# A change to a kernel

A Trainium2 kernel in raw Bass. Each change is traced through the code before it is run; then its result is given, and at the end why.

## The inputs

From the reference program:

~~~python
kernel_name = 'mk_adaln_attn_ffn_d1_seqx_r8_e214e0'
~~~

The reference program's inputs, by name, type and shape:

~~~text
x: float32 [8, 128, 512]
itok_B_0_7: int32 [8]
itok_B_0_23: int32 [8]
L0_cond_W: float32 [512, 512]
L0_cond_Wr: float32 [8, 512]
L0_cond_A: float32 [8, 16, 512]
L0_cond_B: float32 [8, 512, 16]
L0_attn_up_w: float32 [128, 512]
L0_attn_gate_w: float32 [128, 512]
L0_attn_local_point: float32 [128]
L0_attn_local_approx_output: float32 [512, 128]
L0_attn_fuse_weight: float32 [512, 128, 6]
L0_attn_discount_factor: float32 [6]
L0_attn_ffn_gate_w: float32 [1248, 512]
L0_attn_ffn_up_w: float32 [1248, 512]
L0_attn_ffn_down_w: float32 [512, 1248]
L0_cond2_W: float32 [512, 512]
L0_cond2_b: float32 [512]
L0_cond2_lora_As: float32 [32, 512, 16]
L0_cond2_lora_Bs: float32 [32, 16, 512]
L0_ffn_w1: float32 [1376, 512]
L0_ffn_w3: float32 [1376, 512]
L0_ffn_w2: float32 [512, 1376]
L0_ffn_lora_A1: float32 [16, 512]
L0_ffn_lora_B1: float32 [1376, 16]
L0_ffn_lora_A3: float32 [16, 512]
L0_ffn_lora_B3: float32 [1376, 16]
L0_ffn_lora_A2: float32 [16, 1376]
L0_ffn_lora_B2: float32 [512, 16]
~~~

## The kernel

This version passes the check below. Parts that the changes do not touch are left out, as marked.

~~~python
from contextlib import ExitStack
import concourse.bass as bass
from concourse import mybir
ALU = mybir.AluOpType
ACT = mybir.ActivationFunctionType
AX = mybir.AxisListType
F32 = mybir.dt.float32
F32R = mybir.dt.float32r
I32 = mybir.dt.int32
BF16 = mybir.dt.bfloat16
P = 128
BATCH, SEQ, D = 8, 128, 512
# ... lines 13 to 21 left out
F1, F2 = 1248, 1376
# ... lines 23 to 35 left out
KS = 96
# ... lines 37 to 60 left out
F2 = 14
# ... lines 62 to 64 left out
SLOT = [p % RING for p in range(P_FFN)]
P_ONE, P_TWO, BLOCK_PIECES = {}, {}, []
for _q in range(F2):
    for _n in range(2):
        (P_ONE, P_TWO)[_n][_q] = len(SLOT)
# ... lines 70 to 78 left out
for _q in range(F2, len(BLOCKS)):
    if _q == F2 + 2:
        P_PASS = len(SLOT)
        SLOT += [4, 5]
    P_ONE[_q], P_TWO[_q] = len(SLOT), len(SLOT) + 1
# ... lines 84 to 92 left out
RAWS = {"A11": (0, 3840), "A21": (256, 3584), "A12": (512, 3328), "A22": (768, 3072)}
SUM_AT = (1024, 2048)
SUMS = {"S1": 0, "S3": 256, "S4": 512, "S2": 768}
OPERAND = {"A11": (0, 1536), "A12": (256, 1280), "A22": (512, 1024),
           "S1": (768, 0), "S3": (1024, 256), "S4": (1280, 512), "S2": (1536, 768)}
# ... lines 98 to 119 left out
for _what in ([("chunk", 0), ("chunk", 1)] + [("block", F2 + _k) for _k in range(3)] + [("piece", P_PASS), ("piece", P_PASS + 1)]
              + [("block", _q) for _q in range(F2 + 3, END + 1)] + [("piece", P_END)]):
    MERGE[_what] = len(MERGE)
MERGED = {("chunk", 0): 1, ("chunk", 1): 2, ("block", F2): 3, ("block", F2 + 1): 4,
          ("piece", P_PASS): 5, ("piece", P_PASS + 1): 6, ("piece", P_END): 7}
# ... lines 125 to 128 left out
def build(nc, x, ids_b, slot_ids, small, pieces, parts, lora_a, lora_b, stk_up, out):
    with ExitStack() as ctx:
        def sb(name, shape, dt=F32):
            return ctx.enter_context(nc.sbuf_tensor(name, shape, dt))
        def sem(name):
            return ctx.enter_context(nc.semaphore(name))
# ... lines 135 to 147 left out
        raw = sb("raw", [P, 8, N])
# ... lines 149 to 151 left out
        S2 = sb("S2", [KS, 4 * D], F32R)
# ... lines 153 to 174 left out
        raw_flat = raw[:].rearrange("p a n -> p (a n)")
# ... lines 176 to 220 left out
        order_done = sem("order_done")
        approx_done = sem("approx_done")
        p1_done, p2_done, p3_done, p4_done = sem("p1_done"), sem("p2_done"), sem("p3_done"), sem("p4_done")
        p5_done, p6_done, p7_done = sem("p5_done"), sem("p6_done"), sem("p7_done")
        classic_done = sem("classic_done")
        pass_done = sem("pass_done")
        down1_done, down2_done = sem("down1_done"), sem("down2_done")
        merge_done = sem("merge_done")
        hi_first = sem("hi_first")
        stacked_low = sem("stacked_low")
        hi_w = sem("hi_w")
        hi_x = sem("hi_x")
        hi_wr = sem("hi_wr")
        hi_low = sem("hi_low")
        hi_base = sem("hi_base")
        hi_term = sem("hi_term")
        hi_t = sem("hi_t")
        hi_g = sem("hi_g")
        silu = [sem("silu0"), sem("silu1")]
        copied_ab, copied_bc, copied_e = sem("copied_ab"), sem("copied_bc"), sem("copied_e")
        hi_x1 = sem("hi_x1")
        hi_lora = sem("hi_lora")
        hi_su = sem("hi_su")
        coef_done = sem("coef_done")
        logits_copied = sem("logits_copied")
        exp_done = sem("exp_done")
        gates_copied = sem("gates_copied")
        abs_done = sem("abs_done")
        wr_ready = sem("wr_ready")
        lang_done = sem("lang_done")
        slots_ok = sem("slots_ok")
        first_ready = sem("first_ready")
        w_ready = sem("w_ready")
        x_ready = sem("x_ready")
        low_mul = sem("low_mul")
        low_ready = sem("low_ready")
        base_ready = sem("base_ready")
        logits_read = sem("logits_read")
        gap_done = sem("gap_done")
        gates_done = sem("gates_done")
        delta_done = sem("delta_done")
        term_mul = sem("term_mul")
        term_ready = sem("term_ready")
        res_added = sem("res_added")
        t_made = sem("t_made")
        t_ready = sem("t_ready")
        sums_done = sem("sums_done")
        added_b, added_d = sem("added_b"), sem("added_d")
        g_mul = [sem("g_mul0"), sem("g_mul1")]
        g_ready = sem("g_ready")
        pass_added = sem("pass_added")
        g_summed = sem("g_summed")
        out_a, out_b, out_c, out_d = sem("out_a"), sem("out_b"), sem("out_c"), sem("out_d")
        x1_done = sem("x1_done")
        x1_ready = sem("x1_ready")
        lora_ready = sem("lora_ready")
        su_ready = sem("su_ready")
        merged = sem("merged")
# ... lines 279 to 284 stand in the diff
            k = (0, 1, 6, 7, 2, 3)[SLOT[p]]
            return raw[:, k, :]
        def raw_count(p):
# ... lines 288 to 293 stand in the diff
            return 2 * h + m + 1 if m < 2 else 2 * m + h + 1
        def a2_part(h, part):
            return A2S[:, h, :].rearrange("p (k a b r) -> p k a b r", k=KC, a=2, b=TILES)[:, :, part]
        def a2_raw(h):
            return (ga_raw[:, h * KC * KB:(h + 1) * KC * KB]
                    .rearrange("p (b k r) -> p k b r", k=KC, b=TILES))
        def unit(s, c):
            return C1 * s + c
        def side(q):
            return BLOCKS[q][0]
        def is_up(q):
            return BLOCKS[q][1] == "u"
        def number(q):
            return BLOCKS[q][2]
        def chunk_of(q):
# ... lines 309 to 314 stand in the diff
            return (q + side(q)) % 2
        def sum_region(q):
            a = SUM_AT[q % 2]
            return raw_flat[:, a:a + 1024]
        def merge_region(q):
            a = 3072 * (q % 2)
            return raw_flat[:, a:a + 1024]
        def merged_by_dma(q):
            return q - F2 - 1
        def a_free(q):
            return (silu[0], unit(*chunk_of(q)) + 1) if is_up(q) else (out_a, outputs(q))
        def b_free(q):
            return (silu[1], unit(*chunk_of(q)) + 1) if is_up(q) else (out_b, outputs(q))
        def c_free(q):
            return (g_mul[0], unit(*chunk_of(q)) + 1) if is_up(q) else (out_c, outputs(q))
        def a_wait(q):
            return {0: (res_added, 3), 1: (res_added, 5), F2: (silu[1], unit(1, 0) + 1), F2 + 1: (silu[0], unit(1, 1) + 1),
                    F2 + 2: (pass_added, 2), F2 + 3: (pass_added, 6)}.get(q) or a_free(q - 2)
        def b_wait(q):
            return {0: (res_added, 4), 1: (res_added, 6), F2: (g_mul[1], unit(1, 0) + 1), F2 + 1: (g_mul[0], unit(1, 1) + 1),
                    F2 + 2: (pass_added, 3), F2 + 3: (pass_added, 7)}.get(q) or b_free(q - 2)
        def c_wait(q):
            return {0: (res_added, 2), F2: (g_mul[1], unit(1, 1) + 1), F2 + 2: (pass_added, 8)}.get(q) or c_free(q - 1)
        def e_wait(q):
            return {0: (res_added, 1), F2: (silu[1], unit(1, 1) + 1), F2 + 2: (pass_added, 5)}.get(q) or (copied_e, q)
        def bank_a(q):
            return PB[BANK_A[side(q)][q % 2]]
        def bank_b(q):
            return PB[BANK_B[side(q)][q % 2]]
        def bank_c(q):
            return PB[BANK_C[side(q)]]
        def bank_e(q):
            return PB[BANK_E[side(q)]]
        def g_op(s, c, op):
            return G[:, 2 * op + (c // 2 + s) % 2]
        def g_ops(s, c, op, step, part):
            a = 2 * op + (c // 2 + s) % 2
            return G[:, a:a + 2 * step + 1:2 * step, part, :]
        def g_pair(c, part):
            return G[:, 1 + 2 * c:3 + 2 * c, part, :]
        def g_of(c, h):
            return G[:, 1 + 2 * c + h]
        def tail_g(s, c, h):
            return G[:, ((1, 7), (3, 5))[c - TAIL[s]][h]]
        def tail_w(j):
            return wu_at(2 * N * j)
        block = ctx.enter_context(nc.Block())
        @block.sync
        def _(sp):
            for kind, h, c in FIRST:
                if kind == "x":
                    sp.dma_start(X[:, h, c, :], x[h, c]).then_inc(x_in[h][c], 16)
                else:
                    sp.dma_start(raw_slot(P_CW + c), pieces[P_CW + c]).then_inc(raw_in[SLOT[P_CW + c]], 16)
            for p in range(RING, PIECES):
                k, q = BLOCK_PIECES[p - P_FFN] if P_FFN <= p < P_S13 else (None, None)
                if k == 1:
# ... lines 372 to 378 stand in the diff
                else:
                    sp.dma_start(raw_slot(p), pieces[p]).then_inc(raw_in[SLOT[p]], 16)
            for n, (h, c, cols, _) in enumerate(OUTPUTS):
                sp.wait_ge(out_ready, n + 1)
                sp.dma_start(out[h, c, :, cols], X[:, h, c, cols]).then_inc(out_done, 16)
            sp.wait_ge(out_done, 16 * len(OUTPUTS))
        @block.gpsimd
        def _(pool):
            pool.dma_start(sm[:], small).then_inc(small_in, 16)
            pool.dma_start(idb[:], ids_b).then_inc(ids_in, 16)
            pool.dma_start(slot_i[:], slot_ids).then_inc(slots_in, 16)
            pool.wait_ge(slots_ok, 1)
            for b in range(BATCH):
                s = pool.value_load(slot_ok[0:1, b:b + 1], min_val=0, max_val=SLOTS - 1)
                pool.dma_start(ga_raw[:, b * KC * RANK:(b + 1) * KC * RANK], lora_a[s]).then_inc(lora_a_in, 16)
            pool.dma_start(su_raw[:], stk_up[0]).then_inc(su_in, 16)
            def sums_by_dma(q):
                k, n, at = q % 2, q // 2 + 1, SUM_AT[q % 2]
                pool.wait_ge(sum_in[k], 16 * n)
                pool.dma_start(raw_flat[:, at:at + 768], parts[q][:, 1024:1792], accum_op=ALU.add).then_inc(sum_two[k], 16)
            for q in range(F2):
                sums_by_dma(q)
            pool.wait_ge(g_ready, G_SPLIT[0, TAIL[0] - 1, "T4"])
            for b in range(BATCH):
                s = pool.value_load(slot_ok[0:1, b:b + 1], min_val=0, max_val=SLOTS - 1)
                for row in (b % TILES * RANK, KB + b % TILES * RANK):
                    pool.dma_start(gb_raw[row:row + RANK, b // TILES, :], lora_b[s]).then_inc(lora_b_in, 16)
# ... lines 406 to 411 stand in the diff
                pool.wait_ge(delta_out, merged_by_dma(q))
                pool.dma_start(merge_region(q), delta[:], accum_op=ALU.add).then_inc(merged_in, 16)
            for q in range(1, 4):
                su_load(q)
            for q in range(F2 + 2, END + 1):
                if q == F2 + 4:
                    su_load(4)
# ... lines 419 to 424 stand in the diff
                return nc.scalar.activation(o, i, ACT.Copy)
            def x_hi(h, c):
                act.wait_ge(x_in[h][c], 16)
                copy(XS[h][c][:, 0, :], X[:, h, c, :]).then_inc(hi_x, 1)
            def w_hi(p, dst):
                act.wait_ge(raw_in[SLOT[p]], raw_count(p))
                copy(dst[:, 0, :], raw_slot(p)).then_inc(hi_w, 1)
            def gate_low(h):
                act.wait_ge(low_mul, h + 1)
                copy(GATED[h][:, 0, :], T[:, 2 + h, :]).then_inc(hi_low, 1)
            def base_hi(h, c):
                act.wait_ge(base_done, KC * h + c + 1)
                hi = copy(H[h][c][:, 0, :], PB[BASE1[h][c]][:])
                if h == 0:
                    hi = copy(HF[:, 0, c, :], PB[BASE1[h][c]][:])
                hi.then_inc(hi_base, 1)
            act.wait_ge(warm_ready, 1)
            nc.scalar.activation(unused[:], warm[:, 0:1], ACT.Exp)
            for kind, h, c in FIRST:
                if kind == "x":
                    x_hi(h, c)
                elif c:
                    w_hi(P_CW + c, CW[c])
                else:
                    act.wait_ge(raw_in[P_CW], raw_count(P_CW))
                    copy(CW[0][:, 0, 0:P], raw_slot(P_CW)[:, 0:P]).then_inc(hi_first, 1)
                    copy(CW[0][:, 0, P:], raw_slot(P_CW)[:, P:]).then_inc(hi_w, 1)
                    act.wait_ge(small_in, 16)
                    copy(WR[:, :, 0, :], sm[:, S_WR:S_WR + KC * EXPERTS].rearrange("p (k e) -> p k e", k=KC)).then_inc(hi_wr, 1)
            w_hi(P_CA, CA)
            w_hi(P_CB, CB)
            nc.scalar.activation(coef[:], sm[:, S_DISC:S_DISC + ORDERS], ACT.Exp, scale=-1.0).then_inc(coef_done, 1)
            for h in range(HALVES):
                act.wait_ge(logits_t_done, h + 1)
                copy(LT[:, h, :], PB[LOGITS[h]][0:2 * EXPERTS, :]).then_inc(logits_copied, 1)
            act.wait_ge(gap_done, 1)
            nc.scalar.activation(col[:, 5, :], col[:, 4, :], ACT.Exp).then_inc(exp_done, 1)
            for h in range(HALVES):
                act.wait_ge(gates_t_done, h + 1)
                copy(T[:, h, :], PB[GATEST[h]][:]).then_inc(gates_copied, 1)
            for h in range(HALVES):
                gate_low(h)
            for c in range(KC):
                base_hi(0, c)
            w_hi(P_UP, UPW)
            w_hi(P_GATE, GATEW)
            act.wait_ge(coef_done, 1)
            for m in range(ORDERS + 1):
                p = P_AP + m
                act.wait_ge(raw_in[SLOT[p]], raw_count(p))
                scale = coef[:, m - 1:m] if m else 1.0
                nc.scalar.activation(APW[m][:, 0, :], raw_slot(p), ACT.Copy, scale=scale).then_inc(hi_w, 1)
            def term_hi(h, m):
                if m == 0:
                    act.wait_ge(upgate_done, 2 * h + 1)
                    src = PB[UPB[h]][:]
                else:
# ... lines 482 to 498 left out
            def part1_hi(q, free, n):
                act.wait_ge(free, n)
                p, k = P_ONE[q], q % 2
                if q < F2:
                    act.wait_ge(raw_in[SLOT[p]], raw_count(p))
                elif q < F2 + 2:
                    act.wait_ge(merged, MERGED["block", q])
                else:
                    act.wait_ge(merged_in, 16 * merged_by_dma(q))
                copy(WU[:, w_set(q), 0, PART1[k]], raw_flat[:, RAW1[k]]).then_inc(hi_w, 1)
            def part2_hi(q):
                p, k = P_TWO[q], q % 2
# ... lines 511 to 513 left out
                else:
                    act.wait_ge(sums_done, q - F2 + 1)
                copy(WU[:, w_set(q), 0, PART2[k]], raw_flat[:, RAW2[k]]).then_inc(hi_w, 1)
            def delta_hi(q):
                n = merged_by_dma(q)
                if n == 1:
                    act.wait_ge(lora_ready, HALVES)
                else:
                    act.wait_ge(merged_in, 16 * (n - 1))
                act.wait_ge(merge_done, MERGE["block", q] + 1)
# ... lines 524 to 534 left out
            def s2_hi(k):
                act.wait_ge(raw_in[SLOT[P_S2 + k]], raw_count(P_S2 + k))
                copy(S2[:, k * D:(k + 1) * D], raw_slot(P_S2 + k)[0:KS]).then_inc(hi_w, 1)
# ... lines 538 to 632 left out
            def pass_hi(j):
                act.wait_ge(merged, MERGED["piece", P_PASS + j])
                copy(DW[:, j, 0, :], raw_slot(P_PASS + j)).then_inc(hi_w, 1)
            def end_hi():
                act.wait_ge(p4_done, END)
                act.wait_ge(merged, MERGED["piece", P_END])
                copy(tail_w(0)[:, 0, :], raw_slot(P_END)).then_inc(hi_w, 1)
            def su_hi(q):
                act.wait_ge(su_in, 16 * (q + 1))
                if q:
                    act.wait_ge(merge_done, MERGE[("chunk", 1) if q == 1 else ("block", POS[1, 2 * q - 1])] + 1)
# ... lines 644 to 687 left out
            def classic_hi(c, k):
                at = 3072 * c
                k = k if c == 0 else 1 - k
                copy(WU[:, 1 - c, 0, k * N:(k + 1) * N], raw_flat[:, at + k * N:at + (k + 1) * N]).then_inc(hi_w, 1)
# ... lines 692 to 698 left out
            act.wait_ge(merged, MERGED["chunk", 0])
# ... lines 700 to 707 left out
            act.wait_ge(merged, MERGED["chunk", 1])
# ... lines 709 to 745 left out
        @block.vector
        def _(dve):
# ... lines 748 to 758 left out
            def w_lo(p, dst):
                dve.wait_ge(hi_w, p + 1)
                lo(dst[:, 1, :], raw_slot(p), dst[:, 0, :]).then_inc(w_ready, 1)
# ... lines 762 to 773 left out
            def route():
                dve.wait_ge(logits_done, 1)
                ps = PB[LOGITST][:, 0:BATCH * 2 * EXPERTS].rearrange("p (t a e) -> p t a e", t=BATCH, a=2)
                step(V.scalar_tensor_tensor(lg2[:], lang[:], LANG_BIAS, ps[:, :, 0, :], ALU.mult, ALU.add))
                V.tensor_tensor(lg[:], ps[:, :, 1, :], lg2[:], ALU.add).then_inc(logits_read, 1)
                dve.wait_ge(logits_read, 1)
                first_max(lg[:], 0, 1, one1[:])
                step(V.scalar_tensor_tensor(lg2[:], one1[:], -BIG, lg[:], ALU.mult, ALU.add))
                first_max(lg2[:], 2, 3, one2[:])
                V.tensor_tensor(col[:, 4, :], col[:, 2, :], col[:, 0, :], ALU.subtract).then_inc(gap_done, 1)
            def gates():
                dve.wait_ge(exp_done, 1)
                step(V.tensor_scalar(col[:, 6, :], col[:, 5, :], 1.0, 1.0 / SCALING, ALU.add, ALU.mult))
# ... lines 787 to 790 left out
                step(V.tensor_tensor(one1[:], one1[:], one2[:], ALU.add))
# ... lines 792 to 805 left out
            for kind, h, c in FIRST:
# ... lines 807 to 810 left out
                else:
# ... lines 812 to 814 left out
                    lo(CW[0][:, 1, P:], raw_slot(P_CW)[:, P:], CW[0][:, 0, P:]).then_inc(w_ready, 1)
# ... lines 816 to 833 left out
            step(V.tensor_scalar(slot_f[:, 1, :], slot_f[:, 0, :], 0.0, float(SLOTS), ALU.is_lt, ALU.mult))
            step(V.tensor_tensor(slot_f[:, 2, :], slot_f[:, 0, :], slot_f[:, 1, :], ALU.add))
            V.tensor_scalar(slot_ok[:], slot_f[:, 2, :], 0.0, SLOTS - 1.0, ALU.max, ALU.min).then_inc(slots_ok, 1)
            w_lo(P_UP, UPW)
            w_lo(P_GATE, GATEW)
            dve.wait_ge(coef_done, 1)
            for m in range(ORDERS + 1):
                p = P_AP + m
                dve.wait_ge(hi_w, p + 1)
                if m == 0:
                    lo(APW[m][:, 1, :], raw_slot(p), APW[m][:, 0, :]).then_inc(w_ready, 1)
                else:
                    V.scalar_tensor_tensor(APW[m][:, 1, :], raw_slot(p), coef[:, m - 1:m], f32(APW[m][:, 0, :]),
                                           ALU.mult, ALU.subtract).then_inc(w_ready, 1)
            def term(h, m):
                q = T[:, 4 + 2 * h + m % 2, :]
                if m == 1:
                    a, b = PB[UPB[h]][:], T[:, h, :]
                else:
                    a, b = T[:, 4 + 2 * h + (m - 1) % 2, :], T[:, 2 + h if m == 5 else h, :]
                    dve.wait_ge(term_mul, term_count(h, m - 1))
                V.tensor_tensor(q, a, b, ALU.mult).then_inc(term_mul, 1)
            def term_lo(h, m):
                dve.wait_ge(hi_term, split_count(h, m))
                src = T[:, 4 + 2 * h + m % 2, :] if m else PB[UPB[h]][:]
                lo(TERM[h][m][:, 1, :], src, TERM[h][m][:, 0, :]).then_inc(term_ready, 1)
            for h in range(HALVES):
                term_lo(h, 0)
                if h == 0:
                    for c in range(KC):
                        base_lo(1, c)
                dve.wait_ge(upgate_done, 2 * h + 2)
                V.tensor_scalar(T[:, h, :], PB[GATEB[h]][:], small_col(S_LP), None, ALU.subtract).then_inc(delta_done, 1)
                dve.wait_ge(delta_done, 2 * h + 1)
                term(h, 1)
                dve.wait_ge(abs_done, h + 1)
                V.scalar_tensor_tensor(T[:, 2 + h, :], T[:, 2 + h, :], THD, T[:, h, :], ALU.is_le,
                                       ALU.mult).then_inc(delta_done, 1)
                term_lo(h, 1)
            for m in range(2, ORDERS + 1):
                for h in range(HALVES):
                    if m == 5:
                        dve.wait_ge(delta_done, 2 * h + 2)
                    term(h, m)
                for h in range(HALVES):
                    term_lo(h, m)
            def t_add(dst, a, b):
                V.tensor_tensor(dst, a, b, ALU.subtract).then_inc(t_made, 1)
            def t_neg(dst, a, b):
                V.scalar_tensor_tensor(dst, a, -1.0, b, ALU.mult, ALU.subtract).then_inc(t_made, 1)
            def t_lo(op, src, n):
                dve.wait_ge(hi_t, n)
                lo(HT[:, op, :, 1, :], src, HT[:, op, :, 0, :]).then_inc(t_ready, 1)
            def part1_lo(q):
                dve.wait_ge(hi_w, P_ONE[q] + 1)
                k, w = q % 2, WU[:, w_set(q)]
                lo(w[:, 1, PART1[k]], raw_flat[:, RAW1[k]], w[:, 0, PART1[k]]).then_inc(w_ready, 1)
            def part2_lo(q):
# ... lines 892 to 903 stand in the diff
                    two = raw_flat[:, a + 512:a + 1024].rearrange("p (a n) -> p a n", a=2)
                    three = raw_flat[:, a + 256:a + 512].unsqueeze(1).to_broadcast([P, 2, 256])
# ... lines 906 to 916 stand in the diff
                dve.wait_ge(dve_step, n + 1)
                V.tensor_tensor(sum_at(q, "S2"), sum_at(q, "S1"), raws(q, "A11"), ALU.add).then_inc(dve_step, 1)
                dve.wait_ge(dve_step, n + 3)
                V.tensor_tensor(sum_at(q, "S4"), raws(q, "A12"), sum_at(q, "S2"), ALU.add).then_inc(sums_done, 1)
                steps[0] = n + 3
            def tail_lo(j):
                w_lo(P_TAIL + j, tail_w(j))
            def add_b(q):
                dve.wait_ge(copied_bc, q + 1)
                dve.wait_ge(copied_e, q + 1)
                V.tensor_tensor(bank_b(q), bank_b(q), T[:, 4, :], ALU.add).then_inc(added_b, 1)
            def add_d(q):
                dve.wait_ge(p7_done, q + 1)
                V.tensor_tensor(T[:, 5, :], bank_c(q), T[:, 4, :], ALU.add).then_inc(added_d, 1)
            def g_home(s, c, h):
                return T[:, 7 if h and c < TAIL[s] and c % 2 == 0 else 2 + h, :]
            def mul0(s, c):
                q = POS[s, c]
                dve.wait_ge(p4_done, q + 1)
                dve.wait_ge(silu[0], unit(s, c) + 1)
                if s and c == 2:
                    dve.wait_ge(g_ready, G_SPLIT[1, 1])
                elif c:
                    dve.wait_ge(g_ready, G_SPLIT[s, c - 1, 1 if c > TAIL[s] else "T4" if c % 2 == 0 else "T1"])
                V.scalar_tensor_tensor(T[:, 2, :], bank_c(q), -1.0, T[:, 0, :], ALU.mult, ALU.mult).then_inc(g_mul[0], 1)
            def mul1(s, c):
                dve.wait_ge(added_d, POS[s, c] + 1)
                dve.wait_ge(silu[1], unit(s, c) + 1)
                if c > TAIL[s]:
                    dve.wait_ge(g_ready, G_SPLIT[s, c - 1, 1])
                V.scalar_tensor_tensor(g_home(s, c, 1), T[:, 5, :], -1.0, T[:, 1, :], ALU.mult, ALU.mult).then_inc(g_mul[1], 1)
            def t1_sum(s, c):
                dve.wait_ge(g_mul[0], unit(s, c) + 1)
                dve.wait_ge(g_mul[1], unit(s, c) + 1)
                V.tensor_tensor(T[:, 6, :], T[:, 2, :], T[:, 7, :], ALU.subtract).then_inc(g_summed, 1)
            def t23_sums(s, c):
                dve.wait_ge(g_mul[1], unit(s, c) + 1)
                dve.wait_ge(g_ready, G_SPLIT[s, c - 1, "T1"])
                V.scalar_tensor_tensor(T[:, 6, :], T[:, 6, :], -1.0, T[:, 3, :], ALU.mult, ALU.subtract)
                V.tensor_tensor(T[:, 7, :], T[:, 3, :], T[:, 7, :], ALU.subtract).then_inc(g_summed, 1)
            def t4_sum(s, c):
                dve.wait_ge(g_ready, G_SPLIT[s, c, "B21"])
                V.scalar_tensor_tensor(T[:, 2, :], T[:, 6, :], -1.0, T[:, 2, :], ALU.mult, ALU.subtract).then_inc(g_summed, 1)
            def tail_g_lo(s, c, h):
                dve.wait_ge(hi_g, G_SPLIT[s, c, h])
                lo(tail_g(s, c, h)[:, 1, :], T[:, 2 + h, :], tail_g(s, c, h)[:, 0, :]).then_inc(g_ready, 1)
            def t1_lo(s, c):
                dve.wait_ge(hi_g, G_SPLIT[s, c, "T1"])
                lo(g_ops(s, c, B11, T1, 1), T[:, 2:7:4, :], g_ops(s, c, B11, T1, 0)).then_inc(g_ready, 1)
            def t23_lo(s, c):
                dve.wait_ge(hi_g, G_SPLIT[s, c, "T2"])
                lo(g_ops(s, c, T2, 1, 1), T[:, 6:8, :], g_ops(s, c, T2, 1, 0)).then_inc(g_ready, 1)
            def b2_lo(s, c):
                dve.wait_ge(hi_g, G_SPLIT[s, c, "B21"])
                lo(g_ops(s, c, B21, 1, 1), T[:, 2:4, :], g_ops(s, c, B21, 1, 0)).then_inc(g_ready, 1)
            def t4_lo(s, c):
                dve.wait_ge(hi_g, G_SPLIT[s, c, "T4"])
                lo(g_op(s, c, T4)[:, 1, :], T[:, 2, :], g_op(s, c, T4)[:, 0, :]).then_inc(g_ready, 1)
            def x_out(q, name):
                k = number(q)
                c1, c2 = 2 * (k % 2) + q % 2, 2 * (k % 2) + 1 - q % 2
                h, c, src, done, out_n, op = {
                    "a": (0, c1, bank_a(q), p2_done, out_a, ALU.add),
                    "b": (1, c1, bank_b(q), p3_done, out_b, ALU.add),
                    "c": (0, c2, bank_c(q), p4_done, out_c, ALU.subtract),
                    "d": (1, c2, T[:, 5, :], added_d, out_d, ALU.subtract)}[name]
                dve.wait_ge(done, q + 1)
                V.tensor_tensor(X[:, h, c, :], X[:, h, c, :], src, op).then_inc(out_n, 1)
            def steady(q):
                s, c = chunk_of(q - 1)
                up = is_up(q - 1)
                odd = up and c % 2 == 1
                if not up:
                    x_out(q - 1, "c")
                else:
                    if q != F2 + 2:
                        mul0(s, c)
                    if odd:
                        t23_sums(s, c)
# ... lines 996 to 1002 stand in the diff
                elif up and is_up(q):
                    t1_lo(s, c)
                add_b(q)
                if odd:
                    b2_lo(s, c)
                    t4_sum(s, c)
                add_d(q)
                if q < END:
                    part2_lo(q + 1)
                if odd:
                    t4_lo(s, c)
                if second_down(q):
                    held = chunk_of(q - 2)
                    if held[1] == TAIL[s]:
                        for h in range(HALVES):
                            tail_g_lo(*held, h)
                    else:
                        t1_lo(*held)
                if is_up(q):
                    mul1(s, number(q))
                else:
                    x_out(q, "a")
                    x_out(q, "d")
                    if q == LAST - 1:
                        s13_lo()
                    x_out(q, "b")
                if q in (F2 + 5, F2 + 7):
                    su_lo(4 if q == F2 + 5 else 5)
                if q == END - 1:
                    merge_piece(P_END, 6)
                if q == END:
                    w_lo(P_END, tail_w(0))
                    x_out(q, "c")
            def last(q):
                x_out(q - 1, "c")
                for k in range(3):
                    s2_lo(k)
                add_b(q)
                s2_lo(3)
                tail_lo(0)
                add_d(q)
                tail_lo(1)
                for k in range(2):
                    w_lo(P_W2 + k, W2[k])
                mul1(0, C1 - 1)
                mul0(0, C1 - 1)
                w_lo(P_W2 + 2, W2[2])
                for h in range(HALVES):
                    tail_g_lo(0, C1 - 1, h)
                w_lo(P_W2 + 3, W2[3])
            def s13_lo():
                dve.wait_ge(hi_w, P_S13 + 1)
                V.tensor_tensor(S13[LO_A], raw_slot(P_S13)[LO_A], f32(S13[LO_A]), ALU.subtract).then_inc(w_ready, 1)
            def s2_lo(k):
                dve.wait_ge(hi_w, P_S2 + k + 1)
                rows, cols = LO_A if k < 3 else LO_B, slice(k * D, (k + 1) * D)
                V.tensor_tensor(S2[rows, cols], raw_slot(P_S2 + k)[rows], f32(S2[rows, cols]), ALU.subtract).then_inc(w_ready, 1)
# ... lines 1060 to 1062 left out
            def pass_add(ph):
                for n, bank in enumerate(PASS[ph]):
                    o, h = 2 * ph + n // 2, n % 2
                    dve.wait_ge(pass_done, 4 * ph + n + 1)
                    V.tensor_tensor(X[:, h, o, :], PB[bank], X[:, h, o, :], ALU.add).then_inc(pass_added, 1)
# ... lines 1068 to 1070 left out
            def merge_two(kind, which, p):
# ... lines 1072 to 1076 left out
                V.scalar_tensor_tensor(dst, update, SCALING, dst, ALU.mult, ALU.add).then_inc(merged, 1)
            def merge_chunk(c):
                merge_two("chunk", c, P_CLASSIC + 2 * c)
            def merge_block(q):
                merge_two("block", q, P_ONE[q])
            def merge_piece(p, bank):
                dve.wait_ge(raw_in[SLOT[p]], raw_count(p))
                dve.wait_ge(merge_done, MERGE["piece", p] + 1)
                V.scalar_tensor_tensor(raw_slot(p), PB[bank], SCALING, raw_slot(p), ALU.mult, ALU.add).then_inc(merged, 1)
            for k in range(2):
                V.tensor_tensor(HF[:, 1, 2 * k:2 * k + 2, :], f32(HT[:, (B12, B22)[k], :, 0, :]),
                                f32(HT[:, (B12, B22)[k], :, 1, :]), ALU.add).then_inc(dve_step, 1)
# ... lines 1089 to 1102 left out
            sums(0)
            part1_lo(0)
            part2_lo(0)
            for h in range(HALVES):
                for c in range(KC):
                    dve.wait_ge(approx_done, KC * h + c + 1)
                    V.tensor_tensor(X[:, h, c, :], PB[APB[h][c]][:], X[:, h, c, :], ALU.add).then_inc(res_added, 1)
            sums(1)
# ... lines 1111 to 1118 left out
            def x1_add(h, c):
                dve.wait_ge(down1_done, KC * h + c + 1)
                V.tensor_tensor(X[:, h, c, :], PB[DOWNB[h][c]][:], X[:, h, c, :], ALU.add).then_inc(x1_done, 1)
# ... lines 1122 to 1150 left out
            def classic_lo(c, k):
# ... lines 1152 to 1155 left out
                lo(w[:, 1, cols], raw_flat[:, at + k * N:at + (k + 1) * N], w[:, 0, cols]).then_inc(w_ready, 1)
            def classic_mul(c, h):
                dve.wait_ge(classic_done, 4 * c + 2 * h + 2)
                dve.wait_ge(silu[h], unit(1, c) + 1)
                V.tensor_tensor(T[:, 2 + h, :], PB[CLASSB[c][h][1]], T[:, h, :], ALU.mult).then_inc(g_mul[h], 1)
            mask_low(0)
            for c in range(KC):
                base2_lo(0, c)
            mask_low(1)
            merge_chunk(0)
            for k in range(2):
                classic_lo(0, k)
            for c in range(KC):
                base2_lo(1, c)
            dve.wait_ge(base_ready, 4 * KC)
            t_add(q2[B11], q2[B11], q2[B12])
            merge_chunk(1)
            dve.wait_ge(t_made, 5)
            t_add(q2[B12], q2[B22], q2[B12])
            su_lo(1)
            dve.wait_ge(t_made, 6)
            t_neg(q2[B22], q2[B11], q2[B22])
            for k in range(2):
                classic_lo(1, k)
            classic_mul(0, 0)
            t_lo(T1, q2[B11], 5)
            dve.wait_ge(t_made, 7)
            t_neg(q2[B21], q2[B22], q2[B21])
            merge_block(F2)
            classic_mul(0, 1)
            t_lo(T2, q2[B22], 6)
            g_lo(0)
            sums(F2)
            part1_lo(F2)
            t_lo(T3, q2[B12], 7)
            classic_mul(1, 0)
            part2_lo(F2)
            merge_block(F2 + 1)
            classic_mul(1, 1)
            dve.wait_ge(t_made, 8)
            t_lo(T4, q2[B21], 8)
            su_lo(2)
            sums(F2 + 1)
            part1_lo(F2 + 1)
            add_b(F2)
            add_d(F2)
            g_lo(1)
            part2_lo(F2 + 1)
            mul1(1, 2)
            mul0(1, 2)
            t1_sum(1, 2)
            t1_lo(1, 2)
            for j in range(2):
                merge_piece(P_PASS + j, 6 + j)
            add_b(F2 + 1)
            add_d(F2 + 1)
            for j in range(2):
# ... lines 1213 to 1219 stand in the diff
            su_lo(3)
            pass_add(1)
            for q in range(F2 + 2, END + 1):
                steady(q)
            for n, (h, c, cols, bank) in enumerate(OUTPUTS):
                q = END - 1 if c < 2 else END
                first = c % 2 == q % 2
                dve.wait_ge(((out_c, out_a), (out_d, out_b))[h][first], outputs(q))
                dve.wait_ge(down2_done, n + 1)
                V.tensor_tensor(X[:, h, c, cols], PB[bank][:, cols], X[:, h, c, cols], ALU.add).then_inc(out_ready, 1)
        @block.tensor
        def _(pe):
            def product(o, w, xx, cols, start, stop):
                pe.matmul(o, w[:, 1, cols], xx[:, 0, :], start=start, stop=False)
                pe.matmul(o, w[:, 0, cols], xx[:, 1, :], start=False, stop=False)
                return pe.matmul(o, w[:, 0, cols], xx[:, 0, :], start=False, stop=stop)
            def chunk(k):
                return slice(k * P, (k + 1) * P)
            def logits(h, k):
                bank, xk = PB[LOGITS[h]], XS[h][k]
                if k:
                    pe.matmul(bank[0:EXPERTS, :], WR[:, k, 0, :], xk[:, 1, :], start=False, stop=False,
                              skip_group_check=True)
                mm = pe.matmul(bank[0:2 * EXPERTS, :], WR[:, k, :, :].rearrange("p a e -> p (a e)"), xk[:, 0, :],
                               start=(k == 0), stop=(k == KC - 1))
                if k == 0:
                    pe.matmul(bank[0:EXPERTS, :], WR[:, k, 0, :], xk[:, 1, :], start=False, stop=False,
                              skip_group_check=True)
                if k == KC - 1:
                    mm.then_inc(logits_t_done, 1)
            def transpose_logits():
                for h in range(HALVES):
                    pe.wait_ge(logits_copied, HALVES)
                    for t in range(TILES):
                        a = (TILES * h + t) * 2 * EXPERTS
                        mm = pe.transpose(PB[LOGITST][:, a:a + 2 * EXPERTS], LT[:, h, chunk(t)],
                                          sm[0:2 * EXPERTS, S_ID:S_ID + 2 * EXPERTS])
                mm.then_inc(logits_done, 1)
            def low_rank(h, w, bank, ready, count, between=None):
                for k in range(KC):
                    if k == KC - 1 and between:
                        between()
                    pe.wait_ge(ready, count(h, k))
                    mm = product(PB[bank][:], w, XS[h][k], chunk(k), k == 0, k == KC - 1)
                mm.then_inc(low_done, 1)
            def base(xs, banks, ws, p0, frees, between=None):
                for k in range(KC):
                    if k == 2 and between:
                        between()
                    pe.wait_ge(w_ready, p0 + k + 1)
                    for o in range(KC):
                        if k == 0 and frees[o] is not None:
                            pe.wait_ge(*frees[o])
                        product(PB[banks[o]][:], ws[k], xs[k], chunk(o), k == 0, False)
            def add_low(h, banks, w, low, n):
                pe.wait_ge(low_ready, n)
                for o in range(KC):
# ... lines 1277 to 1285 left out
            def base_0(k, between=None):
                pe.wait_ge(x_ready, x_count(0, k))
                pe.wait_ge(*((w_ready, P_CW + k + 1) if k else (first_ready, 1)))
                for o in range(KC):
                    if k == 0 and o == 1:
                        pe.wait_ge(w_ready, P_CW + 1)
# ... lines 1292 to 1305 left out
            pe.wait_ge(w_ready, P_CA + 1)
# ... lines 1307 to 1312 left out
            pe.wait_ge(w_ready, P_CB + 1)
# ... lines 1314 to 1316 left out
            for h in range(HALVES):
                for k in range(2):
                    pe.wait_ge(w_ready, (P_UP, P_GATE)[k] + 1)
# ... lines 1320 to 1326 left out
            for m, h in [(0, 0), (1, 0), (0, 1), (1, 1)] + [(m, h) for m in range(2, ORDERS + 1) for h in range(HALVES)]:
                pe.wait_ge(w_ready, P_AP + m + 1)
# ... lines 1329 to 1361 left out
            def p1(q):
                pe.wait_ge(w_ready, P_ONE[q] + 1)
                pe.wait_ge(*a_wait(q))
                operand_ready(q, "p1", "T1")
                product_of(q, "A11", B11, bank_a(q), True).then_inc(p1_done, 1)
            def p5(q):
                pe.wait_ge(w_ready, P_TWO[q] + 1)
                pe.wait_ge(*e_wait(q))
                operand_ready(q, "p5", "T1")
                product_of(q, "S1", T1, bank_e(q), True).then_inc(p5_done, 1)
            def p6(q):
                pe.wait_ge(w_ready, P_TWO[q] + 1)
                pe.wait_ge(copied_ab, q + 1)
                operand_ready(q, "p6", "T2")
                product_of(q, "S2", T2, bank_b(q), False).then_inc(p6_done, 1)
            def p2(q):
                pe.wait_ge(w_ready, P_TWO[q] + 1)
                pe.wait_ge(copied_ab, q + 1)
                operand_ready(q, "p2", "B21")
                product_of(q, "A12", B21, bank_a(q), False).then_inc(p2_done, 1)
            def p7(q):
                pe.wait_ge(copied_bc, q + 1)
                operand_ready(q, "p7", "T3")
                product_of(q, "S3", T3, bank_c(q), False).then_inc(p7_done, 1)
            def p3(q):
                pe.wait_ge(added_b, q + 1)
                operand_ready(q, "p3", "B22")
                product_of(q, "S4", B22, bank_b(q), False).then_inc(p3_done, 1)
            def p4(q):
                pe.wait_ge(added_d, q + 1)
                operand_ready(q, "p4", "T4")
                product_of(q, "A22", T4, bank_c(q), False).then_inc(p4_done, 1)
            def block(q):
# ... lines 1395 to 1406 left out
            def tail(h, j):
                c = TAIL[0] + j
                pe.wait_ge(w_ready, P_TAIL + j + 1)
# ... lines 1410 to 1414 left out
            def half_step(n, ready):
                ph, j = n // 2, n % 2
                pe.wait_ge(w_ready, P_PASS + j + 1)
# ... lines 1418 to 1424 left out
            def banks_free(what):
                n = MERGE[what]
                if n:
                    prior = [w for w in MERGE if MERGE[w] < n and not (w == ("piece", P_PASS) and what == ("piece", P_PASS + 1))][-1]
                    if prior in MERGED:
                        pe.wait_ge(merged, MERGED[prior])
                    else:
                        pe.wait_ge(delta_out, merged_by_dma(prior[1]))
# ... lines 1433 to 1438 left out
            def merge_down(n, odd):
                for j in range(4):
                    bank = PB[6 + (1 - j % 2 if odd else j % 2)].rearrange("p (o j n) -> p j o n", o=2, j=2)[:, j // 2]
                    o = S2_B + n % 2 * 2 * P
                    mm = pe.matmul(bank, S2[:, chunk(2 + 4 * (n // 2) + j)], S2[:, o:o + 2 * P], start=True, stop=True)
# ... lines 1444 to 1447 left out
            def merge_block(q):
                banks_free(("block", q))
                (merge_up if is_up(q) else merge_down)(number(q), q % 2)
            def merge_piece(p, c, cols, bank):
                banks_free(("piece", p))
                pe.matmul(PB[bank][:, cols], S2[:, chunk(c)], S2[:, S2_B:S2_B + D], start=True, stop=True).then_inc(merge_done, 1)
# ... lines 1454 to 1461 left out
            for q in range(1, F2):
                block(q)
# ... lines 1464 to 1494 left out
            def merge_first():
                pe.wait_ge(w_ready, P_S13 + 1)
# ... lines 1497 to 1503 left out
            def classic(c, h, k, free, n):
                pe.wait_ge(w_ready, P_CLASSIC + 2 * c + 2)
# ... lines 1506 to 1529 left out
            pe.wait_ge(w_ready, P_S2 + 4)
# ... lines 1531 to 1535 left out
            for j in range(2):
                merge_piece(P_PASS + j, j, slice(0, D), 6 + j)
# ... lines 1538 to 1551 left out
            for q in range(F2 + 2, END + 1):
                block(q)
            pe.wait_ge(w_ready, P_END + 1)
            free = [a_free(END - 1), b_free(END - 1), (merged, MERGED["piece", P_END]), (delta_out, merged_by_dma(END)),
# ... lines 1556 to 1657 left out
~~~

## The check

Each version is built for the chip and then run in the instruction-level simulator with its race detector on. The run must end, and the outputs must be finite and agree with the reference within bounds. A version can fail by a data race, a semaphore race, a deadlock, NaN or inf, wrong values, a read of memory that it has not written, or a refusal by the build. The simulator fills memory that was never written with NaN and refuses most reads of bytes that still belong to an earlier tile. The race detector takes semaphore waits and drains, with what follows from them, as order. Queue order serves between TensorE's matmuls and transposes, except in the row-tile case below; on another engine it does not order a compute instruction's write after an earlier compute instruction's read, whatever the distance. It also counts as data races, when nothing orders them, two engines on one PSUM bank and 32-partition quadrant, reads included; two matmuls from different row tiles of one tiling mode into one bank and quadrant; and two Pool instructions in which different Q7 cores both read or both write the same 16 partitions, the cores being counted from each operand's start partition. A wait on an engine's compute instruction covers its earlier compute instructions. Most reads of SBUF or PSUM bytes last written under another tensor's name are refused, padding included.

## Change 1, to the kernel above

~~~diff
--- before.py
+++ after.py
@@ -279,6 +279,7 @@
         delta_out, merged_in = sem("delta_out"), sem("merged_in")
         out_ready = sem("out_ready")
         dve_step = sem("dve_step")
+        pool_step = sem("pool_step")
         def f32(ap):
             return ap.bitcast(F32)
         def raw_slot(p):
@@ -288,6 +289,8 @@
             return 16 * SLOT[:p + 1].count(SLOT[p])
         def before_in_slot(p):
             return max([q for q in range(p) if SLOT[q] == SLOT[p]] or [P_TWO[LAST - 1]])
+        def done_with(p):
+            return p + 1 if p in P_ONE.values() and p > P_PASS else p
         def term_count(h, m):
             return 2 * (m - 1) + h + 1
         def split_count(h, m):
@@ -309,6 +312,12 @@
             return side(q), number(q)
         def outputs(q):
             return 4 * side(q) + number(q) + 1
+        def raws(q, name):
+            a = RAWS[name][q % 2]
+            return raw_flat[:, a:a + 256]
+        def sum_at(q, name):
+            a = SUM_AT[q % 2] + SUMS[name]
+            return raw_flat[:, a:a + 256]
         def second_down(q):
             return not is_up(q) and not is_up(q - 1)
         def w_set(q):
@@ -372,7 +381,7 @@
                     if q > 1:
                         sp.wait_ge(w_ready, P_TWO[q - 2] + 1)
                     sp.dma_start(sum_region(q), parts[q][:, 0:1024]).then_inc(sum_in[q % 2], 16)
-                sp.wait_ge(w_ready, (P_TWO[F2] if p in (P_PASS, P_PASS + 1) else before_in_slot(p)) + 1)
+                sp.wait_ge(w_ready, (P_TWO[F2] if p in (P_PASS, P_PASS + 1) else done_with(before_in_slot(p))) + 1)
                 if k == 0:
                     a11 = slice(256 * (q % 2), 256 * (q % 2) + 256)
                     sp.dma_start(raw_slot(p)[:, a11], pieces[p][:, a11]).then_inc(raw_in[SLOT[p]], 16)
@@ -406,6 +415,16 @@
             def su_load(q):
                 pool.wait_ge(su_ready, q)
                 pool.dma_start(su_raw[:], stk_up[q]).then_inc(su_in, 16)
+            def sums(q):
+                n = 3 * (merged_by_dma(q) - 1)
+                pool.wait_ge(merged_in, 16 * merged_by_dma(q))
+                pool.wait_ge(w_ready, max(P_TWO[q - 2], P_PASS + 1) + 1)
+                nc.gpsimd.tensor_tensor(sum_at(q, "S1"), raws(q, "A21"), raws(q, "A22"), ALU.add).then_inc(pool_step, 1)
+                nc.gpsimd.tensor_tensor(sum_at(q, "S3"), raws(q, "A11"), raws(q, "A21"), ALU.add).then_inc(pool_step, 1)
+                pool.wait_ge(pool_step, n + 1)
+                nc.gpsimd.tensor_tensor(sum_at(q, "S2"), sum_at(q, "S1"), raws(q, "A11"), ALU.add).then_inc(pool_step, 1)
+                pool.wait_ge(pool_step, n + 3)
+                nc.gpsimd.tensor_tensor(sum_at(q, "S4"), raws(q, "A12"), sum_at(q, "S2"), ALU.add).then_inc(sums_done, 1)
             def merge_by_dma(q):
                 for p in (P_ONE[q], P_TWO[q]):
                     pool.wait_ge(raw_in[SLOT[p]], raw_count(p))
@@ -419,6 +438,7 @@
                 if q == F2 + 8:
                     su_load(5)
                 merge_by_dma(q)
+                sums(q)
         @block.scalar
         def _(act):
             def copy(o, i):
@@ -892,12 +912,6 @@
                 dve.wait_ge(hi_w, P_TWO[q] + 1)
                 k, w = q % 2, WU[:, w_set(q)]
                 lo(w[:, 1, PART2[k]], raw_flat[:, RAW2[k]], w[:, 0, PART2[k]]).then_inc(w_ready, 1)
-            def raws(q, name):
-                a = RAWS[name][q % 2]
-                return raw_flat[:, a:a + 256]
-            def sum_at(q, name):
-                a = SUM_AT[q % 2] + SUMS[name]
-                return raw_flat[:, a:a + 256]
             def sums(q):
                 if q < F2:
                     a = SUM_AT[q % 2]
@@ -906,11 +920,7 @@
                     dve.wait_ge(sum_two[q % 2], 16 * (q // 2 + 1))
                     V.tensor_tensor(two, two, three, ALU.add).then_inc(sums_in, 1)
                     return
-                if q < F2 + 2:
-                    dve.wait_ge(merged, MERGED["block", q])
-                else:
-                    dve.wait_ge(merged_in, 16 * merged_by_dma(q))
-                    dve.wait_ge(w_ready, max(P_TWO[q - 2], P_PASS + 1) + 1)
+                dve.wait_ge(merged, MERGED["block", q])
                 n = steps[0]
                 V.tensor_tensor(sum_at(q, "S1"), raws(q, "A21"), raws(q, "A22"), ALU.add).then_inc(dve_step, 1)
                 V.tensor_tensor(sum_at(q, "S3"), raws(q, "A11"), raws(q, "A21"), ALU.add).then_inc(dve_step, 1)
@@ -996,7 +1006,8 @@
                     elif c < TAIL[s]:
                         t1_sum(s, c)
                 if q < END:
-                    sums(q + 1)
+                    if q < F2:
+                        sums(q + 1)
                     part1_lo(q + 1)
                 if odd:
                     t23_lo(s, c)
@@ -1213,7 +1224,6 @@
                 w_lo(P_PASS + j, DW[:, j])
             mul1(1, 3)
             mul0(1, 3)
-            sums(F2 + 2)
             part1_lo(F2 + 2)
             pass_add(0)
             part2_lo(F2 + 2)
~~~

### Trace

1. The hunks in order.
 - `pool_step` is a new semaphore.
 - `done_with(p)` turns a `P_ONE` piece beyond `P_PASS` into `p + 1`.
 - `raws` and `sum_at` move to the scope of `build`.
 - SP's slot-reuse wait now goes through `done_with`.
 - Pool gains `sums(q)`: four adds over `raw_flat`, with waits on `merged_in`, `w_ready` and `pool_step`, and an increment of `sums_done`.
 - Pool calls it after each `merge_by_dma(q)`, q = 16..END (F2 = 14).
 - The DVE copies of `raws` and `sum_at` go, as does the DVE branch for q ≥ F2 + 2.
 - `steady` calls `sums(q + 1)` only for q < F2, and the explicit `sums(F2 + 2)` goes.

2. Operands. `raw` is `sb("raw", [P, 8, N])`, float32 in SBUF. Each add takes [128, 256] float32 inputs and output, with no PSUM operand. The Trainium skill's GPSIMD page gives `tensor_tensor` on that engine as an ordinary elementwise op. All operands start at partition 0, so core k handles the same 16 partitions for every operand and the different-core rule of the check is not touched. The names `raws`, `sum_at` and `raw_flat` are all in enclosing scope for both engines. Nothing here is refused.

3. Addresses for q = 16. A11 is at 0, A21 at 256, A12 at 512, A22 at 768, and the sums are at 1024..2047. For q = 17 the values are A11 3840, A21 3584, A12 3328, A22 3072, with sums at 2048..3071. `merge_region(q)` is 0..1023 or 3072..4095, exactly the four raws. The pieces are waited for in `merge_by_dma` on `raw_in`, and the accumulating DMA by `pool.wait_ge(merged_in, 16 * merged_by_dma(q))`: 16 for q = 16, 32 for q = 17. Pool therefore reads landed bytes.

4. Dependent adds on Pool. For q = 16, n = 0: S1 brings `pool_step` to 1 and S3 to 2. S2 waits for 1 and reads S1. S2 brings it to 3, and S4 waits for 3. For q = 17, n = 3: S1 gives 4, S3 5, S2 6, with waits at 4 and 6. For q = END the same spacing of three holds. Could S3's increment meet the wait meant for S1? S3 comes after S1 on one engine and each core works through them in order, so S3's completion covers S1. Every read of a Pool result has a completion wait between.

5. Overwriting the sum region. S1(q) writes where q − 2 had its sums. The readers were ACT's `part2_hi(q - 2)`, DVE's `part2_lo(q - 2)` and Pool's own S2 and S4. `pool.wait_ge(w_ready, max(P_TWO[q - 2], P_PASS + 1) + 1)` waits for the DVE read. That read waited for `hi_w`, the ACT copy, and the copy waited for `sums_done`, hence S4. The chain covers all of them.
 For q = 16 the region 1024..2047 is raw indices 2 and 3, slots 4 and 5, which hold the pass pieces. The threshold is P_PASS + 2, after both `w_lo(P_PASS + j, ...)`. Those came after `merge_piece` and ACT's copies. For q = 17, 2048..3071 was last used by block 15, and P_TWO[15] is below P_PASS + 1 in the DVE order. This closes too.

6. Overwriting the raws. Formerly `part1_lo(q)` followed `sums(q)` on DVE, so P_ONE[q] + 1 implied the sums. Now Pool may still be reading when part 1 is split. Can SP load P_ONE[18] over slot 0 too soon? `done_with(P_ONE[16])` = P_ONE[16] + 1 = P_TWO[16], so SP waits for P_TWO[16] + 1. That needs `part2_lo(16)`, then `part2_hi(16)` with `act.wait_ge(sums_done, q - F2 + 1)` = 3, then Pool's S4 of q = 16. The P_TWO slot already had that threshold. A predecessor such as P_ONE[14] is below P_PASS and keeps its old value, rightly, since DVE still does sums 14 and 15. P_END's slot assignment is in left-out lines; if its predecessor is a late P_ONE the same rule covers it.

7. `sums_done` now has two incrementing engines. DVE gives 1 (q = 14) and 2 (q = 15); Pool gives 3 for q = 16. Could Pool's increment meet ACT's wait for 2? Pool first waits for `w_ready` P_PASS + 2. DVE reaches that after `part2_lo(15)`, which needs ACT's copy made after its wait for 2. Both DVE increments and ACT's wait precede Pool's first. No semaphore race follows.

8. Readers downstream. `part2_lo(q)` on DVE waits for `hi_w`, produced after ACT's wait on `sums_done`. `part1_lo(q)` waits for `hi_w`, and ACT's `part1_hi` waited for `merged_in`. DVE therefore still sees merged raws without its own removed wait.

9. Other uses of the removed DVE waits. Waiting on its own `w_ready` covered DVE work up to `part2_lo(q - 2)`. Who else leaned on that?
 - T[:, 5] is rewritten by `add_d(q)`, which waits `p7_done`. Bank C is gated by `c_wait`, that is `g_mul[0]` or `out_c` of q − 1, or for q = 16 `pass_added` 8, all issued after `mul1` or `x_out(..., "d")`.
 - T[:, 2] in `mul0` follows a `g_ready` wait.
 - T[:, 6] in `t1_sum` follows `g_mul` waits, whose own `added_d` waits cover the earlier `t4_sum`.
 - X in `x_out`: "a" goes through `p2_done`, which needs `w_ready` P_TWO[q] + 1; "b" through `added_b`; "c" and "d" through `added_d`.
 - After the pass pieces, `t23_sums(1, 3)` waits `g_mul[1]` and `g_ready` at T1.
 None needs the removed wait.

10. DVE trips. Trips below F2 keep their sums: the last q + 1 is at most F2, and sums 14 and 15 are called explicitly. From q = 16 on, `steady` skips them and Pool supplies q = 16..END, one each. The skipped and supplied ranges match.

11. Deadlock. Pool now blocks in `sums(q)` before issuing `merge_by_dma(q + 1)`. For q = 16 it needs both pass pieces split. Those need `merged` and PE's piece merges, whose `banks_free` asks only for `delta_out` ≥ 1 (block 16), and `pass_hi` asks only for `merged`. No printed line on that path needs `merged_in` 32. ACT's overall order is left out, so an early `delta_hi(18)`, waiting for 32, cannot be excluded by print.
 In a middle trip, q = 20, Pool waits for P_TWO[18] + 1. `merge_by_dma(21)` already needed raws whose slots were freed at P_TWO[19] + 1, a stronger condition. SP's later P_ONE wait equals the P_TWO wait next in its own queue, and merging needs both pieces, so no new cycle arises. The last trip, END, waits on P_TWO[END - 2] + 1, which is set in `steady(END - 3)`.

12. The `su_load` calls. `su_load(4)` at q = 18 needs `su_ready` 4, from `su_lo(3)` before the steady loop; its load was issued before the Pool loop. `su_load(5)` at q = 22 needs `su_lo(4)`, in `steady(19)`. That trip needs sums for 20, which Pool has already done. `su_lo(5)` in `steady(21)` follows `part2_lo(22)`, and Pool reaches both `su_load(5)` and sums(22) without it. No cycle.

13. Weighing. Arithmetic and operands are the same, moved between engines, so the values stay. The riskiest new access is Pool's reading of the raws while SP refills the slot; it is closed by `done_with(before_in_slot(p))` together with `act.wait_ge(sums_done, q - F2 + 1)`. The residual doubt is the left-out ACT order around the pass pieces. The forecast is that the check passes.

Verdict before the run: it passes the check (chance of passing: 88 in 100).

### Result

The version passed the check. It also gave the right result on a Trainium2 chip.

## Why change 1 passed

A near version failed with a data race:

~~~text
RaceCondition: Single-core race (core 0)
WRITE(raw) without proper synchronization with prior op READ(raw) which is Pool instruction #54, but this WRITE is only synchronized with Pool instructions through #4. The current op is SDMA packets on HWDGE queue of SP (qSPDynamicHW) engines 0,1,2,3,4,5,6,7,8,9,10,11,12,13,14,15 (#90 on engine 0).
Prior Instruction I-573 :  PL TensorTensor wait:S[pool_step]>=1 out=[dt.float32@raw_set+1792:[[4096, 128], [1, 256]]] in=[dt.float32@raw_set+1024:[[4096, 128], [1, 256]], dt.float32@raw_set:[[4096, 128], [1, 256]]] op=AluOpType.add  update:S[pool_step]++1
[cut]
~~~

From that version to this one:

~~~diff
--- before.py
+++ after.py
@@ -290,4 +290,6 @@
         def before_in_slot(p):
             return max([q for q in range(p) if SLOT[q] == SLOT[p]] or [P_TWO[LAST - 1]])
+        def done_with(p):
+            return p + 1 if p in P_ONE.values() and p > P_PASS else p
         def term_count(h, m):
             return 2 * (m - 1) + h + 1
@@ -380,5 +382,5 @@
                         sp.wait_ge(w_ready, P_TWO[q - 2] + 1)
                     sp.dma_start(sum_region(q), parts[q][:, 0:1024]).then_inc(sum_in[q % 2], 16)
-                sp.wait_ge(w_ready, (P_TWO[F2] if p in (P_PASS, P_PASS + 1) else before_in_slot(p)) + 1)
+                sp.wait_ge(w_ready, (P_TWO[F2] if p in (P_PASS, P_PASS + 1) else done_with(before_in_slot(p))) + 1)
                 if k == 0:
                     a11 = slice(256 * (q % 2), 256 * (q % 2) + 256)
~~~

The place most easily broken is the refill of a raw slot. Before the change, DVE ran `sums(q)` ahead of `part1_lo(q)`. A wait on an engine's compute instruction covers its earlier compute instructions, so SP's wait for `P_ONE[q] + 1` on `w_ready` also covered the sums. With the sums on Pool that cover is gone: `part1_lo` waits for `hi_w`, and `part1_hi` waits for `free` and `merged_in`, not for the sums.

The near version lacked `done_with`. Its message names Pool's add that waits `pool_step` ≥ 1, writes `raw` at 1792 and reads 1024 and 0. That is S2 of block 16, reading S1 and A11. The unordered WRITE is a DMA on SP's queue, which fits the load of piece `P_ONE[18]` into slot 0: columns 0 to 511 of `raw`, A11 and A21.

`done_with(before_in_slot(p))` turns the threshold into `P_TWO[16] + 1`. That count needs `part2_lo(16)`, then ACT's `part2_hi(16)` behind `act.wait_ge(sums_done, q - F2 + 1)`, here 3, then Pool's S4. S4 waits for `pool_step` 3, so S1, S3 and S2 are covered too. The wait chain comes from the code; that a wait on an engine's compute instruction covers its earlier compute instructions comes from the check's rules.

The trace in hindsight. The forecast was right. Step 6 decided it: it asked whether SP could refill slot 0 while Pool still read, and followed `P_TWO[16] + 1` to `sums_done` 3, the very hazard the near version met. Step 6 leans on `part2_hi`, whose first branch is left out, though the `sums_done` branch is printed. Step 11 left ACT's order around the pass pieces open, with an early `delta_hi(18)` waiting for `merged_in` 32; the run ended, so no such deadlock exists. The slot that precedes `P_END`, left out in step 6, raised no race either.

To carry over. When reads move from one engine to another, find every refill whose wait counted on the old engine's order, and check that its semaphore value now follows from the new engine's completion.
